# Two-layer graph network: neighbour sums, then edge attention with segment softmax

A Trainium2 kernel in raw Bass, and a series of changes to it. Each change is traced through the code, then its result is given.

The kernel runs two graph layers over N = 12500 nodes and E = 412500 edges, in tiles of T = 128 edges and groups of GT = 8 tiles. In layer 0 SP loads indices into idx, Pool gathers source rows into gbuf, Vector builds one-hot windows in oh, PE multiplies them into one half of ps_s, Vector carries sums over tile borders, and ACT copies the windows into acc0. Where the flag allows it, each of FAST bodies also handles K tiles through a count matrix: products of lo_hot and key_hot are collected in counts, multiplied with table3 into dense_ps, joined in dsum, transposed into dense_t and added to acc0b; otherwise the general loops gather every tile. Layer 1 scores the edges, finds segment maxima with scans and sums weighted messages. Each queue runs its own program, and semaphores such as oh_set, summed, acc_set, built, added, kept, dense_made, dsum_set and dsum_t order them.

## The inputs

The reference program's inputs, by name, type and shape:

~~~text
x: float32 [12500, 64]
src: int32 [412500]
dst: int32 [412500]
edge_attr_16: float32 [412500, 16]
L0_gnn_W: float32 [64, 64]
L0_gnn_b: float32 [64]
L1_gnn_W_l: float32 [64, 64]
L1_gnn_b_l: float32 [64]
L1_gnn_W_r: float32 [64, 64]
L1_gnn_b_r: float32 [64]
L1_gnn_W_e: float32 [16, 64]
L1_gnn_att: float32 [4, 16]
L1_gnn_bias: float32 [64]
L1_gnn_gamma: float32 [64]
L1_gnn_beta: float32 [64]
~~~

## The kernel

This version passes the check below. Parts that the changes do not touch are left out, as marked.

~~~python
import concourse.bass as bass
from concourse import mybir
from contextlib import ExitStack
F32 = mybir.dt.float32
BF16 = mybir.dt.bfloat16
I32 = mybir.dt.int32
I16 = mybir.dt.int16
ALU = mybir.AluOpType
ACT = mybir.ActivationFunctionType
AX = mybir.AxisListType
ENG = mybir.EngineType
N = 12500
E = 412500
C = 64
H = 4
HC = C // H
ED = 16
T = 128
GT = 8
SLOTS = 4
GE = GT * T
BODIES = -(-E // (SLOTS * GE))
GROUPS = BODIES * SLOTS
BLK = -(-(GROUPS * GT) // T)
TILES = BLK * T
NP, NJ = 125, 100
JC = 4
CHUNKS = NJ // JC
NW = N + T
CD = C + H
BIG = 1.0e38
SLOPE = 0.2
LN_EPS = 1e-5
BN_EPS = 1e-5
DEN_EPS = 1e-16
PARTS = 5
JP = NJ // PARTS
JE = 10
ENDS = NJ // JE
REAL = -(-E // T)
SLOTS0 = 3
FG = 2 * SLOTS0
K = 29
DW = 6
PIECES = [range(k, min(k + 8, K)) for k in range(0, K, 8)]
HI = -(-N // T)
FAST = -(-REAL // (FG * GT + K))
DENSE0 = FAST * FG * GT
DENSE = FAST * K
assert DENSE0 + DENSE <= TILES
def gnn_kernel(nc, x, src_cols, dst_rows, dst_cols, first_dst, last_dst, edge_rows, w0, b0, w_l, b_l, w_r, b_r, w_e,
               att, bias, gamma, beta, out):
    ctx = ExitStack()
    with ctx:
        def sb(name, shape, dt=F32):
            return ctx.enter_context(nc.sbuf_tensor(name, shape, dt))
        def pb(name, shape, dt=F32):
            return ctx.enter_context(nc.psum_tensor(name, shape, dt))
        def sem(name):
            return ctx.enter_context(nc.semaphore(name))
        def dram(name, shape, dt=F32):
            return nc.dram_tensor(name, shape, dt, kind="Internal").ap()
# ... lines 63 to 85 left out
        RING = SLOTS * GT * C + 2 * GE + HI * 3 * C // 2
# ... lines 87 to 89 left out
        for key, size in sizes.items():
            offs[key] = at
            at += size
        def piece(key):
            return ring[:, offs[key]:offs[key] + sizes[key]]
        gbuf = piece("g").rearrange("p (s t c) -> p s t c", s=SLOTS, t=GT)
# ... lines 96 to 187 left out
        def blocks(ap):
            return ap.rearrange("p (b e) -> p b e", e=T)
# ... lines 190 to 212 left out
        def acc_to(c):
            return ps_s[0:NP, c % 2, GE // 2:GE // 2 + JC * C]
# ... lines 215 to 274 left out
        N_CONST = 14
        N_W = 10 + GT
        COUNTS = -(-(NJ + 1) // GT)
        def wait(eng, s, value):
            if not isinstance(value, int) or value > 0:
                eng.wait_ge(s, value)
        def each_body(eng, body):
            body(0)
            with eng.Fori(1, BODIES - 1) as i:
                body(i)
            body(BODIES - 1)
        def behind(i, s, lag):
            g = i * SLOTS + s - lag
            if isinstance(i, int) and not 0 <= g < GROUPS:
                return None
            return g, (s - lag) % SLOTS, i + (s - lag) // SLOTS
        def chunks_of(q):
            return range(q * JP // JC, (q + 1) * JP // JC) if 0 <= q < PARTS else ()
        def in_registers(engine, row, start, count, largest):
            return nc.values_load_multi_w_load_instructions(
                row[0:1, bass.ds(start, count)], engines=[engine], min_val=0, max_val=largest,
                skip_runtime_bounds_check_because="dst holds node numbers, and the flag bounds the rest")[1]
        def tile_bases(engine, g):
            return in_registers(engine, base_row, g * GT, GT, N)
        def either(eng, engine, fast, general):
            eng.wait_ge(flags_set, 1)
            allowed = nc.values_load_multi_w_load_instructions(
                flag_i[0:1, 0:1], engines=[engine], min_val=0, max_val=1,
                skip_runtime_bounds_check_because="the flag is 0 or 1")[1][0]
            with eng.If(allowed == 1):
                fast()
            with eng.Else():
                general()
        def fast_bodies(eng, body):
            body(0)
            with eng.Fori(1, FAST - 1) as i:
                body(i)
            body(FAST - 1)
        def before_group(i, s):
            return None if isinstance(i, int) and i * FG + s == 0 else i * FG + s - 1
        def rounds(i, s):
            return i * (FG // SLOTS0) + s // SLOTS0 + 1
        block = ctx.enter_context(nc.Block())
        @block.sync
        def _(sp):
            sp.dma_start(blocks(dst_i), dst_rows.rearrange("(b p) e -> p b e", p=T)).then_inc(dst_in, 16)
            sp.dma_start(xs[:, :], x.rearrange("(p j) c -> p (j c)", j=NJ)).then_inc(x_in, 16)
            sp.dma_start(dst_t, dst_cols).then_inc(dstt_in, 16)
            sp.dma_start(first_all, first_dst.partition_broadcast(T)).then_inc(ends_in, 16)
            sp.dma_start(last_all, last_dst.partition_broadcast(T)).then_inc(ends_in, 16)
            def layer0(i, slots=range(SLOTS)):
                for s in slots:
                    wait(sp, gathered[0][s], i * (16 * GT))
                    sp.dma_start(idx[:, s, :], src_cols[:, bass.ds((i * SLOTS + s) * GT, GT)]).then_inc(idx_in[0][s], 16)
            layer0(0, range(SLOTS0))
            sp.dma_start(src_d[:], src_cols[:, DENSE0:DENSE0 + K]).then_inc(src_in, 16)
            for q in range(PARTS):
                sp.wait_ge(table_set, q + 1)
                sp.dma_start(agg_n[:, q * JP:(q + 1) * JP, :], hs3[:, q * JP:(q + 1) * JP, :]).then_inc(table_out, 16)
            sp.wait_ge(loc_set, 1)
            sp.dma_start(loc_rows.rearrange("(b p) e -> p b e", p=T), blocks(loc_b)).then_inc(loc_out, 16)
            sp.wait_ge(start_set, 1)
            for h in range(H):
                sp.dma_start(start_rows[:, h, :].rearrange("(b p) e -> p b e", p=T), blocks(start_b)).then_inc(start_out, 16)
            sp.wait_ge(xsum_set, 1)
            sp.dma_start(stage[:, 0:HI - 1, :], agg_table[0:(HI - 1) * T, :].rearrange("(h l) c -> l h c", l=T)).then_inc(stage_in, 16)
            sp.dma_start(stage[0:N - (HI - 1) * T, HI - 1, :], agg_table[(HI - 1) * T:N, :]).then_inc(stage_in, 16)
            def fast0(i):
                first, last = (isinstance(i, int) and i == at for at in (0, FAST - 1))
                for s in range(SLOTS0 if first else 0, FG):
                    slot = s % SLOTS0
                    wait(sp, gathered[0][slot], (rounds(i, s) - 1) * (16 * GT))
                    sp.dma_start(idx[:, slot, :], src_cols[:, bass.ds((i * FG + s) * GT, GT)]).then_inc(idx_in[0][slot], 16)
                    if s == SLOTS0 and not last:
                        sp.wait_ge(keys_set, i + 1)
                        sp.dma_start(src_d[:], src_cols[:, bass.ds(DENSE0 + (i + 1) * K, K)]).then_inc(src_in, 16)
            def general0():
                layer0(0, range(SLOTS0, SLOTS))
                with sp.Fori(1, BODIES - 1) as i:
                    layer0(i)
                layer0(BODIES - 1)
            either(sp, ENG.SP, lambda: fast_bodies(sp, fast0), general0)
            for c in range(CHUNKS):
                sp.wait_ge(xl_kept, c + 1)
                sp.wait_ge(xr_kept, c + 1)
                sp.dma_start(xl_n[:, c * JC:(c + 1) * JC, :], lr_keep[:, c % 2]).then_inc(lr_out[c % 2], 16)
                sp.dma_start(xr_n[:, c * JC:(c + 1) * JC], xr_parts[:, c % 2]).then_inc(lr_out[c % 2], 16)
# ... lines 362 to 364 left out
            for b in range(2):
                sp.wait_ge(lr_out[b], 32 * len(range(b, CHUNKS, 2)))
            def layer1(i):
                for s in range(SLOTS):
                    g = i * SLOTS + s
                    wait(sp, gathered[1][s], i * (16 * GT))
                    if isinstance(i, int) and i == 0:
                        sp.wait_ge(gather_done, 1)
                    sp.dma_start(idx[:, s, :], src_cols[:, bass.ds(g * GT, GT)]).then_inc(idx_in[1][s], 16)
                    bases = tile_bases(ENG.SP, g)
                    wait(sp, g_made, g - SLOTS + 1)
                    wait(sp, segmax_set, g - SLOTS + 1)
                    sp.dma_start(eat[:, s, :], edge_rows[bass.ds(g * T, T), :]).then_inc(edge_in[s], 16)
                    sp.dma_start(locr[:, s, :], loc_rows[bass.ds(g * GT, GT), :].rearrange(
                        "t e -> (t e)").partition_broadcast(T)).then_inc(edge_in[s], 16)
                    sp.dma_start(start[0:GT * H, s, 0:T], start_rows[bass.ds(g * GT, GT), :, :].rearrange(
                        "t h e -> (t h) e")).then_inc(edge_in[s], 16)
                    for t in range(GT):
                        sp.dma_start(xrw[:, s, t], xr_table[bass.ds(bases[t], T)]).then_inc(xrw_in[s], 16)
            each_body(sp, layer1)
            for q in range(PARTS):
# ... lines 386 to 390 left out
        def _(pool):
            g = nc.gpsimd
            g.iota(iota_i[:], [[1, T]], base=0, channel_multiplier=0).then_inc(consts_set, 1)
            g.iota(part_i[:], [[1, 1]], base=0, channel_multiplier=1).then_inc(consts_set, 1)
            g.iota(node_i[:], [[1, NJ + 1]], base=0, channel_multiplier=NJ).then_inc(consts_set, 1)
            g.iota(hund_i[:], [[NJ, NP + 1]], base=0, channel_multiplier=0).then_inc(consts_set, 1)
            g.iota(chan_i[:, 0:C], [[1, H], [0, HC]], base=0, channel_multiplier=0).then_inc(consts_set, 1)
            g.iota(chan_i[:, C:CD], [[1, H]], base=0, channel_multiplier=0).then_inc(consts_set, 1)
            g.memset(ones[:], 1.0).then_inc(consts_set, 1)
            g.memset(ones_b[:], 1.0).then_inc(consts_set, 1)
            g.memset(eps_ln[:], LN_EPS).then_inc(consts_set, 1)
            g.memset(eps_bn[:], BN_EPS).then_inc(consts_set, 1)
            g.memset(zeros, 0.0).then_inc(consts_set, 1)
            g.memset(web[:], 0.0).then_inc(consts_set, 1)
            g.iota(key_i[:], [[1, DW * HI]], base=0, channel_multiplier=0).then_inc(consts_set, 1)
            g.memset(zero1[:], 0.0).then_inc(consts_set, 1)
            pool.wait_ge(rows_set, 1)
            for k in range(COUNTS):
                wait(pool, counted, k - 1)
                for t in range(min(GT, NJ + 1 - k * GT)):
                    j = k * GT + t
                    g.indirect_dma_start(out=found[:, k % 2, t, :], out_offset=None, in_=dst_rows,
                                         in_offset=bass.IndirectOffsetOnAxis(ap=rowidx[:, j:j + 1], axis=0)
                                         ).then_inc(found_in[k % 2], 16)
            def gather(layer, n, s, rnd, table, ready, used, slots=SLOTS):
                wait(pool, used, n - slots + 1)
                pool.wait_ge(idx_in[layer][s], 16 * rnd)
                pool.wait_ge(*ready)
                pool.sem_inc(slot_free, 1)
                for t in range(GT):
                    g.indirect_dma_start(out=gbuf[:, s, t, :], out_offset=None, in_=table,
                                         in_offset=bass.IndirectOffsetOnAxis(ap=idx[:, s, t:t + 1], axis=0)
                                         ).then_inc(gathered[layer][s], 16)
            def gather0(n, s, rnd, slots):
                gather(0, n, s, rnd, agg_table, (table_out, 16 * PARTS), summed[0], slots)
            pool.wait_ge(counted, COUNTS)
            either(pool, ENG.Pool,
                   lambda: fast_bodies(pool, lambda i: [gather0(i * FG + s, s % SLOTS0, rounds(i, s), SLOTS0) for s in range(FG)]),
                   lambda: each_body(pool, lambda i: [gather0(i * SLOTS + s, s, i + 1, SLOTS) for s in range(SLOTS)]))
            for b in range(2):
                pool.wait_ge(lr_out[b], 32 * len(range(b, CHUNKS, 2)))
            each_body(pool, lambda i: [gather(1, i * SLOTS + s, s, i + 1, xl_table, (lr_out[0], 32 * len(range(0, CHUNKS, 2))),
                                              msg_set) for s in range(SLOTS)])
        @block.vector
        def _(dve):
            v = nc.vector
            steps = [0]
            def link(ins):
                steps[0] += 1
                ins.then_inc(v_step, 1)
                dve.wait_ge(v_step, steps[0])
# ... lines 442 to 459 left out
            v.memset(firsts[:], 0.0)
            v.memset(runmax[:], -BIG).then_inc(consts_f, 1)
            dve.wait_ge(dst_in, 16)
            v.tensor_copy(dst_f, dst_i).then_inc(dstf_set, 1)
# ... lines 464 to 477 left out
            def count(k):
                n = min(GT, NJ + 1 - k * GT)
                at = slice(k * GT, k * GT + n)
                dve.wait_ge(found_in[k % 2], sum(16 * min(GT, NJ + 1 - r * GT) for r in range(k % 2, k + 1, 2)))
                wait(dve, counted, k)
                link(v.tensor_tensor(less[:, 0:n, :], found[:, k % 2, 0:n, :],
# ... lines 484 to 501 left out
            v.scalar_tensor_tensor(hs3, hs3, 0.0, rstd[:].unsqueeze(2).to_broadcast([NP, NJ, C]),
                                   ALU.max, ALU.mult).then_inc(h_set, 1)
            count(3)
            dve.wait_ge(dstt_in, 16)
# ... lines 506 to 515 left out
            count(5)
            v.tensor_scalar(start_b, start_b, -BIG, None, ALU.mult).then_inc(start_set, 1)
            v.memset(open_[:, 0:1], 0.0)
            v.memset(alone[:, 0:1], 0.0)
# ... lines 520 to 544 left out
            link(v.tensor_tensor(chain, chain, equal_all[0:H, :], ALU.mult))
            v.tensor_scalar(chain, chain, 2 * BIG, -BIG, ALU.mult, ALU.add).then_inc(flags_set, 1)
            for k in range(9, COUNTS):
                count(k)
# ... lines 549 to 566 left out
            def onehot(layer, g, b, start=0, size=GT):
                if start == 0:
                    wait(dve, summed[layer], g - 1)
                at, tiles = bass.ds(g * GT + start, size), slice(start, start + size)
                v.tensor_tensor(oh[:, b, tiles, 0:T - 1], loc[:, at].unsqueeze(2).to_broadcast([T, size, T - 1]),
                                iota_b[:, 0:T - 1].unsqueeze(1).to_broadcast([T, size, T - 1]), ALU.is_equal)
                last = v.tensor_copy(oh[:, b, tiles, T - 1], lastm[:, at])
                if start + size == GT:
                    last.then_inc(oh_set[layer], 1)
            def windows(b, rows):
                return ps_s[0:rows, b, :].rearrange("p (t n) -> p t n", n=T)
            def carry_lasts(layer, w, b, rows):
                dve.wait_ge(summed[layer], w + 1)
                v.tensor_copy(lastsum[0:rows, b, 1:GT + 1], windows(b, rows)[:, :, T - 1])
                v.tensor_copy(lastsum[0:rows, b, 0:1], lastsum[0:rows, 1 - b, GT:GT + 1]).then_inc(lastsum_set[layer], 1)
            def carry_wide(layer, w, b, rows):
                dve.wait_ge(lastsum_set[layer], w + 1)
                v.tensor_tensor(windows(b, rows)[:, :, T - 1], windows(b, rows)[:, :, T - 1], wide[0:rows, bass.ds(w * GT, GT)],
                                ALU.mult).then_inc(firsts_set[layer], 1)
            def keeps(layer, w, b, rows, which):
                return (alone, open_)[which][0:rows, bass.ds(w * GT, GT)] if layer == 0 else keep[:, b, which, :]
            def carry_drop(layer, w, b, rows):
                if layer == 1:
                    dve.wait_ge(drop_set, w + 1)
                dve.wait_ge(lastsum_set[layer], w + 1)
                v.tensor_tensor(joined[0:rows, :], keeps(layer, w, b, rows, 1), lastsum[0:rows, b, 0:GT],
                                ALU.mult).then_inc(prior_set[layer], 1)
            def carry_own(layer, w, b, rows):
                dve.wait_ge(prior_set[layer], w + 1)
                v.tensor_tensor(joined[0:rows, :], joined[0:rows, :], windows(b, rows)[:, :, 0], ALU.add).then_inc(joined_set[layer], 1)
            def carry_scan(layer, w, b, rows):
                dve.wait_ge(joined_set[layer], w + 1)
                wait(dve, firsts_sb[layer], w)
                v.tensor_tensor_scan(firsts[0:rows, b, :], keeps(layer, w, b, rows, 0), joined[0:rows, :],
                                     firsts[0:rows, 1 - b, GT - 1:GT], ALU.mult, ALU.add).then_inc(firsts_sb[layer], 1)
            def carry_firsts(layer, w, b, rows):
                dve.wait_ge(firsts_sb[layer], w + 1)
                v.tensor_copy(windows(b, rows)[:, :, 0], firsts[0:rows, b, :]).then_inc(firsts_set[layer], 1)
            def carry0(w, b):
                def step1():
                    carry_lasts(0, w, b, C)
                    carry_wide(0, w, b, C)
                    carry_drop(0, w, b, C)
                return [step1, lambda: carry_own(0, w, b, C), lambda: carry_scan(0, w, b, C),
                        lambda: carry_firsts(0, w, b, C)]
            def split_table():
                for h in range(2):
                    at = slice(h * HI // 2, (h + 1) * HI // 2)
                    dve.wait_ge(split_a, h + 1)
                    v.tensor_tensor(stage[:, at], stage[:, at], table3[:, at, 0, :], ALU.subtract).then_inc(split_v, 1)
                for h in range(2):
                    at = slice(h * HI // 2, (h + 1) * HI // 2)
                    dve.wait_ge(split_a, h + 3)
                    dve.wait_ge(split_v, h + 1)
                    v.tensor_tensor(table3[:, at, 2, :], stage[:, at], table3[:, at, 1, :], ALU.subtract).then_inc(split_v, 1)
            def keys(i):
                dve.wait_ge(src_in, 16 * (i + 1))
                v.tensor_scalar(lo_i[:], src_d[:], T - 1, None, ALU.bitwise_and).then_inc(low_set, 1)
                v.tensor_scalar(hi_i[:], src_d[:], T.bit_length() - 1, None, ALU.arith_shift_right).then_inc(low_set, 1)
                dve.wait_ge(low_set, 2 * i + 2)
                v.tensor_copy(lo_f[:], lo_i[:])
                v.scalar_tensor_tensor(key_f[:], loc[:, bass.ds(DENSE0 + i * K, K)], float(HI), hi_i[:],
                                       ALU.mult, ALU.add).then_inc(keys_set, 1)
                dve.wait_ge(keys_set, i + 1)
            def hot(i, k):
                wait(dve, built, i * K + k - (1 if k > 0 else 0))
                v.tensor_scalar(lo_hot[:, k % 2, :], iota_b[:], lo_f[:, k:k + 1], None, ALU.is_equal)
                v.tensor_scalar(key_hot[:, k % 2, :], iota_k[:], key_f[:, k:k + 1], None, ALU.is_equal).then_inc(hot_set, 1)
            def add_first(i, k, place):
                to = counts[:, bass.ds(place, HI)]
                if k == 0:
                    dve.wait_ge(zeroed, i + 1)
                    dve.wait_ge(zeroed_v, i + 1)
                dve.wait_ge(built, i * K + k + 1)
                wait(dve, kept, i * K + k)
                wait(dve, added, i * K + k)
                v.tensor_tensor(to, to, built_to[k % 2][:, 0, 0:HI], ALU.add).then_inc(added, 1)
            def dense_rows(i):
                dve.wait_ge(part_set, i + 1)
                v.tensor_tensor(part3, dense_ps[:, 1, :], part3, ALU.add).then_inc(half_set, 1)
                dve.wait_ge(half_set, i + 1)
                wait(dve, dsum_t, i)
                v.tensor_tensor(dsum[:, C:2 * C], dense_ps[:, 0, :], part3, ALU.add).then_inc(dsum_set, 1)
            def dense_add(i):
                first = in_registers(ENG.DVE, base_row, DENSE0 + i * K, 1, N)[0]
                to = acc0b[:, bass.ds(first, T)]
                dve.wait_ge(acc_zero, 1)
                wait(dve, dense_set, i)
                dve.wait_ge(dsum_t, i + 1)
                v.tensor_tensor(to, to, dense_t[C:2 * C, :], ALU.add).then_inc(dense_set, 1)
            def clear():
                v.memset(counts_w[:, T * HI // 4:], 0.0).then_inc(zeroed_v, 1)
            def fast0(i):
                last = isinstance(i, int) and i == FAST - 1
                for s in range(FG):
                    piece = PIECES[s] if s < len(PIECES) else ()
                    if piece:
                        places = in_registers(ENG.DVE, place_row, i * K + piece[0], len(piece), (T - DW) * HI)
                    w = before_group(i, s)
                    steps = carry0(w, (s - 1) % 2) if w is not None else []
                    for r in range(max(6, len(piece))):
                        if r < len(steps):
                            steps[r]()
                        if r in (4, 5) and not (last and s == FG - 1):
                            onehot(0, i * FG + s + 1, (s + 1) % 2, (r - 4) * GT // 2, GT // 2)
                        if r < len(piece):
                            add_first(i, piece[r], places[r])
                            if piece[r] + 2 < K:
                                hot(i, piece[r] + 2)
                    if s == len(PIECES):
                        dense_rows(i)
                        if not last:
                            clear()
                            keys(i + 1)
                            hot(i + 1, 0)
                            hot(i + 1, 1)
                        dense_add(i)
            def fast_loop():
                split_table()
                keys(0)
                onehot(0, 0, 0)
                dve.wait_ge(split_v, 4)
                clear()
                hot(0, 0)
                hot(0, 1)
                fast_bodies(dve, fast0)
                for step in carry0(FAST * FG - 1, 1):
                    step()
                dve.wait_ge(dense_set, FAST)
                dve.sem_inc(dense_done, 1)
            def layer0(i, s):
                n, w = behind(i, s, 0), behind(i, s, 1)
                if n is not None:
                    onehot(0, n[0], s % 2)
                if w is not None:
                    for step in carry0(w[0], w[1] % 2):
                        step()
            def general_loop():
                each_body(dve, lambda i: [layer0(i, s) for s in range(SLOTS)])
                layer0(BODIES, 0)
                dve.sem_inc(dense_done, 1)
            either(dve, ENG.DVE, fast_loop, general_loop)
# ... lines 709 to 718 left out
            def centre(q):
                at = slice(q * JP, (q + 1) * JP)
                dve.wait_ge(x1_set, (q + 1) * JP // JC)
                link(v.tensor_reduce(mean[:, at], xs3[:, at, :], AX.X, ALU.add))
                link(v.tensor_scalar(mean[:, at], mean[:, at], 1.0 / C, None, ALU.mult))
                v.tensor_tensor(hs3[:, at, :], xs3[:, at, :], mean[:, at].unsqueeze(2).to_broadcast([NP, JP, C]),
                                ALU.subtract).then_inc(cent1_set, 1)
            def variance(q):
                at = slice(q * JP, (q + 1) * JP)
                dve.wait_ge(sq1_set, q + 1)
                link(v.tensor_reduce(rstd[:, at], squares1[:, q % 2], AX.X, ALU.add))
                v.tensor_scalar(rstd[:, at], rstd[:, at], 1.0 / C, None, ALU.mult).then_inc(var_set, 1)
            def normed(q):
                at = slice(q * JP, (q + 1) * JP)
                dve.wait_ge(std_set, q + 2)
                link(v.reciprocal(rstd[:, at], rstd[:, at]))
                dve.wait_ge(cent1_set, q + 1)
                v.scalar_tensor_tensor(hs3[:, at, :], hs3[:, at, :], 0.0, rstd[:, at].unsqueeze(2).to_broadcast([NP, JP, C]),
                                       ALU.max, ALU.mult).then_inc(h_set, 1)
            def split_xr(c):
                b = c % 2
# ... lines 740 to 752 left out
                    normed(q - 1)
                for c in chunks_of(q - 2):
                    if c > 0:
                        split_xr(c - 1)
            split_xr(CHUNKS - 1)
            def one_hot_t(n, s, rnd):
                dve.wait_ge(edge_in[s], 48 * (rnd + 1))
                wait(dve, g_made, n - 1)
                v.tensor_scalar(oht[:, s % 2, :], locr[:, s, :], part_f[:, 0:1], None, ALU.is_equal).then_inc(oht_set, 1)
            link(v.tensor_tensor(cont, cont, alone[0:H, :], ALU.add))
            link(v.tensor_scalar(cont, cont, 2 * BIG, -BIG, ALU.mult, ALU.add))
            v.memset(start[:, :, T:T + 1], 0.0).then_inc(consts_f, 1)
            dve.wait_ge(consts_f, 2)
            one_hot_t(0, 0, 0)
            def layer1(i, s):
                n, y, z, w, ahead = (behind(i, s, lag) for lag in (0, 1, 2, 3, -1))
                if z is not None:
                    z, zs, zr = z
                    zb = zs % 2
                    dve.wait_ge(exp_set, z + 1)
                    v.tensor_scalar(resc[:], by_tile[:], expt[:, T:T + 1], None, ALU.mult).then_inc(resc_set, 1)
                if y is not None:
# ... lines 775 to 777 left out
                    dve.wait_ge(lt_made, y + 1)
                    v.tensor_tensor_scan(fwd[:], start[0:GT * H, ys, 0:T], lt_ps, -BIG, ALU.add, ALU.max).then_inc(fwd_set, 1)
                if w is not None:
                    w, wb = w[0], w[1] % 2
# ... lines 782 to 788 left out
                if z is not None:
                    at = bass.ds(z * GT, GT)
                    dve.wait_ge(ext_made, 2 * z + 2)
                    wait(dve, summed[1], z - 1)
                    v.tensor_tensor(keep[:, zb, 0, :], resc_ps, alone[:, at], ALU.mult).then_inc(keep_set, 1)
                    w8 = ext_ps.rearrange("p (t h) -> p t h", t=GT)
                    v.tensor_copy(msg[:, zb, :, C:CD], w8)
# ... lines 796 to 807 left out
                if y is not None:
                    dve.wait_ge(carry_set, y + 1)
                    dve.wait_ge(tails_made, y + 1)
                    v.tensor_tensor_scan(runmax[:, 1:GT + 1], chain[:, bass.ds(y * GT, GT)], tails_ps, runmax[:, 0:1],
                                         ALU.min, ALU.max).then_inc(runmax_set, 1)
                if w is not None:
                    carry_firsts(1, w, wb, CD)
                if y is not None:
                    dve.wait_ge(runmax_set, y + 1)
                    v.tensor_tensor(before[:], runmax[:, 0:GT], cont[:, bass.ds(y * GT, GT)], ALU.min).then_inc(before_set, 1)
                    dve.wait_ge(before_set, y + 1)
                    v.tensor_tensor(beforex[:].rearrange("k (t h) -> k t h", h=H), before[:].unsqueeze(2).to_broadcast([H, GT, H]),
                                    ident[0:H, 0:H].unsqueeze(1).to_broadcast([H, GT, H]), ALU.mult).then_inc(beforex_set, 1)
                if n is not None:
                    n = n[0]
                    dve.wait_ge(gathered[1][s], 16 * GT * (i + 1))
                    dve.wait_ge(g_made, n + 1)
                    v.tensor_tensor(lr, rows_to, gbuf[:, s].rearrange("p t c -> p (t c)"), ALU.add).then_inc(row_set, 1)
                if y is not None:
                    dve.wait_ge(hist_made, y + 1)
                    v.tensor_copy(hist[:], hist_ps).then_inc(hist_set, 1)
                if n is not None:
                    dve.wait_ge(row_set, n + 1)
                    v.scalar_tensor_tensor(lr, lr, SLOPE, lr, ALU.mult, ALU.max).then_inc(leaky_set, 1)
                if y is not None:
                    dve.wait_ge(hist_set, y + 1)
                    v.tensor_tensor_scan(fwd[:], start[0:GT * H, ys, 0:T], lt_ps, hist[:, 0:1], ALU.add, ALU.max).then_inc(fwdh_set, 1)
                if n is not None:
                    dve.wait_ge(leaky_set, n + 1)
                    v.tensor_tensor(lr.rearrange("p (t c) -> p t c", t=GT), lr.rearrange("p (t c) -> p t c", t=GT),
                                    att_s[:].unsqueeze(1).to_broadcast([T, GT, C]), ALU.mult).then_inc(prod_set, 1)
                if y is not None:
                    dve.wait_ge(fwdh_set, y + 1)
                    v.tensor_tensor_scan(segmax[:, ::-1], start[0:GT * H, ys, 1:T + 1][:, ::-1], fwd[:, ::-1], -BIG,
                                         ALU.add, ALU.max).then_inc(segmax_set, 1)
                if ahead is not None:
                    one_hot_t(*ahead)
# ... lines 845 to 854 left out
            def num(c):
                return ps_s[0:NP, c % 2, :].rearrange("p (k e) -> p k e", k=2)[:, :, 0:JE // 2 * CD].rearrange(
                    "p k (j d) -> p k j d", d=CD)
            def rden_of(c):
                return rden[:, c % 2].rearrange("p (k j) h -> p k j h", k=2)
# ... lines 860 to 878 left out
            def sum_squares(q):
                dve.wait_ge(sq_set, q + 1)
                v.tensor_reduce(sq_sum[:, q, :], sq[:, q % 2, :].rearrange("p (j c) -> p c j", c=C), AX.X,
                                ALU.add).then_inc(sqsum_set, 1)
# ... lines 883 to 894 left out
            def finish(q):
                at = slice(q * JP, (q + 1) * JP)
                dve.wait_ge(gelu_set, q + 1)
                v.tensor_tensor(hs3[:, at, :], y3[:, at, :], xs3[:, at, :], ALU.add).then_inc(y_done, 1)
# ... lines 899 to 906 left out
        def _(act):
# ... lines 908 to 933 left out
            a.activation(dinv[:], dinv[:], ACT.Sqrt, bias=ones[0:NP, 0:1]).then_inc(root_set, 1)
            def keep_sums(layer, w, b, rows, acc, tiles=range(GT), bases=None):
                if bases is None:
                    bases = tile_bases(ENG.Activation, w)
                act.wait_ge(firsts_set[layer], 2 * w + 2)
                for t in tiles:
                    wait(act, acc_set[layer], w * GT + t)
                    act.wait_ge(flags_set, 1)
                    a.activation(acc[:, bass.ds(bases[t], T)], ps_s[0:rows, b, t * T:(t + 1) * T],
                                 ACT.Copy).then_inc(acc_set[layer], 1)
# ... lines 944 to 946 left out
            def split_table():
                act.wait_ge(stage_in, 32)
                act.wait_ge(loc_out, 16)
                act.wait_ge(start_out, 16 * H)
                for k in range(2):
                    for h in range(2):
                        at = slice(h * HI // 2, (h + 1) * HI // 2)
                        wait(act, split_v, h + 1 if k == 1 else 0)
                        a.activation(table3[:, at, k, :], stage[:, at], ACT.Copy).then_inc(split_a, 1)
            def clear():
                a.activation(counts_w[:, 0:T * HI // 4], zero1[:, 0:1].to_broadcast([T, T * HI // 4]), ACT.Copy).then_inc(zeroed, 1)
            def keep_counts(i, k, place):
                if k == 0:
                    act.wait_ge(zeroed, i + 1)
                    act.wait_ge(zeroed_v, i + 1)
                wait(act, kept, i * K + k)
                act.wait_ge(built, i * K + k + 1)
                act.wait_ge(flags_set, 1)
                a.activation(counts[:, bass.ds(place + HI, (DW - 1) * HI)], built_to[k % 2][:, 1, 0:(DW - 1) * HI],
                             ACT.Copy).then_inc(kept, 1)
            def dense_part(i):
                act.wait_ge(dense_made, i + 1)
                wait(act, dsum_t, i)
                a.activation(part3, dense_ps[:, 2, :], ACT.Copy).then_inc(part_set, 1)
            def fast0(i):
                last = isinstance(i, int) and i == FAST - 1
                for s in range(FG):
                    w = before_group(i, s)
                    piece = PIECES[s] if s < len(PIECES) else ()
                    if piece:
                        places = in_registers(ENG.Activation, place_row, i * K + piece[0], len(piece), (T - DW) * HI)
                    if w is not None:
                        bases = tile_bases(ENG.Activation, w)
                    for r in range(GT + 3):
                        if r < len(piece):
                            keep_counts(i, piece[r], places[r])
                        if w is not None and r >= 3:
                            keep_sums(0, w, (s - 1) % 2, C, acc0, [r - 3], bases)
                    if s == len(PIECES):
                        dense_part(i)
                        if not last:
                            clear()
            def fast_loop():
                split_table()
                act.wait_ge(split_v, 4)
                clear()
                fast_bodies(act, fast0)
                keep_sums(0, FAST * FG - 1, 1, C, acc0)
                act.wait_ge(acc_set[0], FAST * FG * GT)
                act.sem_inc(gather_done, 1)
            def layer0(i, s):
                w = behind(i, s, 1)
                if w is not None:
                    keep_sums(0, w[0], w[1] % 2, C, acc0)
            def general_loop():
                each_body(act, lambda i: [layer0(i, s) for s in range(SLOTS)])
                layer0(BODIES, 0)
                act.wait_ge(acc_set[0], GROUPS * GT)
                act.sem_inc(gather_done, 1)
            either(act, ENG.Activation, fast_loop, general_loop)
            def square(q):
                act.wait_ge(cent1_set, q + 1)
                wait(act, var_set, q)
                a.activation(squares1[:, q % 2].rearrange("p j c -> p (j c)"), hs[:, q * JP * C:(q + 1) * JP * C],
                             ACT.Square).then_inc(sq1_set, 1)
            def root(q):
                at = slice(q * JP, (q + 1) * JP)
                act.wait_ge(var_set, q + 2)
                a.activation(rstd[:, at], rstd[:, at], ACT.Sqrt, bias=eps_ln[:, 0:1]).then_inc(std_set, 1)
            def turned(c):
                act.wait_ge(h1_t, c + 1)
                wait(act, lr_ps, c - 1)
                a.activation(h_turn[0:C, c % 2].rearrange("p k q -> p (k q)"), ps_s[0:C, c % 2, 0:JC * NP],
                             ACT.Copy).then_inc(h1t_set, 1)
# ... lines 1021 to 1062 left out
        def _(pe):
# ... lines 1064 to 1070 left out
            def turn_rows(c, to):
                for k in range(JC):
                    last = m.transpose(ps_s[0:C, c % 2, k * NP:(k + 1) * NP], hs3[:, c * JC + k, :], ident[0:NP, 0:NP])
                last.then_inc(to, 1)
            pe.wait_ge(rows_set, 1)
            pe.wait_ge(h_set, 1)
            for c in range(CHUNKS + 1):
# ... lines 1078 to 1080 left out
                if c > 0:
# ... lines 1082 to 1086 left out
                    last.then_inc(lin_ps, 1)
            def sums(layer, g, b, rows, rows_of, tiles=range(GT)):
                if tiles[0] == 0:
                    pe.wait_ge(oh_set[layer], g + 1)
                    wait(pe, acc_set[layer], (g - 1) * GT)
                for t in tiles:
                    last = m.matmul(ps_s[0:rows, b, t * T:(t + 1) * T], rows_of(t), oh[:, b, t, :], start=True, stop=True)
                if tiles[-1] == GT - 1:
                    last.then_inc(summed[layer], 1)
            def layer0(i, s):
                pe.wait_ge(gathered[0][s], 16 * GT * (i + 1))
                sums(0, i * SLOTS + s, s % 2, C, lambda t: gbuf[:, s, t, :])
            def build(i, k):
                pe.wait_ge(hot_set, i * K + k + 1)
                for s in (added, kept):
                    wait(pe, s, i * K + k - (1 if k > 0 else 0))
                if k == 1:
                    wait(pe, dense_set, i)
                m.matmul(built_to[k % 2][:, 0, 0:HI], lo_hot[:, k % 2, :], key_hot[:, k % 2, 0:HI], start=True, stop=True)
                m.matmul(built_to[k % 2][:, 1, 0:(DW - 1) * HI], lo_hot[:, k % 2, :], key_hot[:, k % 2, HI:DW * HI],
                         start=True, stop=True).then_inc(built, 1)
            def dense(i):
                by_hi = counts.rearrange("p (d h) -> p h d", h=HI)
                pe.wait_ge(added, i * K + K)
                pe.wait_ge(kept, i * K + K)
                for h in range(HI):
                    last = m.matmul(dense_ps.rearrange("p k c -> p (k c)"), by_hi[:, h, :], table3[:, h].rearrange("p k c -> p (k c)"),
                                    start=(h == 0), stop=(h == HI - 1))
                last.then_inc(dense_made, 1)
            def dense_turn(i):
                pe.wait_ge(consts_f, 1)
                pe.wait_ge(dsum_set, i + 1)
                m.transpose(dense_t, dsum[:], ident[:]).then_inc(dsum_t, 1)
            def fast0(i):
                for s in range(FG):
                    piece = PIECES[s] if s < len(PIECES) else ()
                    for r in range(max(GT // 2, len(piece))):
                        if r < len(piece):
                            build(i, piece[r])
                        if r == 0:
                            pe.wait_ge(gathered[0][s % SLOTS0], 16 * GT * rounds(i, s))
                        if r < GT // 2:
                            sums(0, i * FG + s, s % 2, C, lambda t: gbuf[:, s % SLOTS0, t, :], range(2 * r, 2 * r + 2))
                    if s == len(PIECES) - 1:
                        dense(i)
                    elif s == len(PIECES):
                        dense_turn(i)
            either(pe, ENG.PE, lambda: fast_bodies(pe, fast0), lambda: each_body(pe, lambda i: [layer0(i, s) for s in range(SLOTS)]))
            pe.wait_ge(gather_done, 1)
            pe.wait_ge(dense_done, 1)
            def product(d):
                pe.wait_ge(h1t_set, d + 1)
                wait(pe, xl_kept, d - 1)
                wait(pe, xr_kept, d - 1)
                for k in range(JC):
                    last = m.matmul(ps_g[0:NP, d % 2, k * 2 * C:(k + 1) * 2 * C], h_turn[:, d % 2, k, :], wlr[:], start=True, stop=True)
                last.then_inc(lr_ps, 1)
            pe.wait_ge(ones_row, 1)
# ... lines 1145 to 1159 left out
            def layer1(i, s):
# ... lines 1161 to 1167 left out
                if z is not None:
# ... lines 1169 to 1174 left out
                    pe.wait_ge(resc_set, z + 1)
                    m.matmul(resc_ps, by_chan[:], resc[:], start=True, stop=True).then_inc(ext_made, 1)
                if n is not None:
                    n = n[0]
# ... lines 1179 to 1182 left out
                if y is not None:
                    pe.wait_ge(consts_f, 1)
                    pe.wait_ge(tails_set, y + 1)
                    m.matmul(tails_ps, by_head[:], tails[:], start=True, stop=True).then_inc(tails_made, 1)
                if n is not None:
                    pe.wait_ge(consts_f, 1)
# ... lines 1189 to 1195 left out
                if y is not None:
                    pe.wait_ge(consts_f, 1)
                    pe.wait_ge(beforex_set, y + 1)
                    m.matmul(hist_ps, beforex[:], ones[0:H, 0:1], start=True, stop=True).then_inc(hist_made, 1)
                if z is not None:
                    pe.wait_ge(msg_set, z + 1)
# ... lines 1202 to 1222 left out
_INS = ["x", "src_cols", "dst_rows", "dst_cols", "first_dst", "last_dst", "edge_rows", "L0_gnn_W", "L0_gnn_b", "L1_gnn_W_l",
        "L1_gnn_b_l", "L1_gnn_W_r", "L1_gnn_b_r", "L1_gnn_W_e", "L1_gnn_att", "L1_gnn_bias", "L1_gnn_gamma", "L1_gnn_beta"]
def lay_out(inputs):
    import numpy as _np
    def tiles(a, pad):
        padded = _np.full((TILES * T,) + a.shape[1:], pad, a.dtype)
        padded[:E] = a
        return padded.reshape((TILES, T) + a.shape[1:])
# ... lines 1231 to 1238 left out
def kernel(**inputs):
# ... lines 1240 to 1245 left out
    for name in _INS:
        a = laid[name]
        arrays[f"in_{name}_dram"] = a
        args.append(nc.dram_tensor(f"in_{name}_dram", a.shape, _mybir.dt.from_np(a.dtype), kind="ExternalInput").ap())
    args.append(nc.dram_tensor("out_dram", (N, C), F32, kind="ExternalOutput").ap())
# ... lines 1251 to 1254 left out
~~~

## The check

Each version is built for the chip and then run in the instruction-level simulator with its race detector on. The run must end, and the outputs must be finite and agree with the reference within bounds. A version can fail by a data race (a PSUM bank conflict among them), a semaphore race, a deadlock, NaN or inf, wrong values, a read of memory that it has not written, or a refusal by the build. The simulator fills memory that was never written with NaN and refuses most reads of bytes that still belong to an earlier tile.

## Change 1, to the kernel above

~~~diff
--- before.py
+++ after.py
@@ -692,6 +692,8 @@
                 fast_bodies(dve, fast0)
                 for step in carry0(FAST * FG - 1, 1):
                     step()
+                dense_rows(FAST - 1)
+                dense_add(FAST - 1)
                 dve.wait_ge(dense_set, FAST)
                 dve.sem_inc(dense_done, 1)
             def layer0(i, s):
@@ -759,8 +761,6 @@
                 dve.wait_ge(edge_in[s], 48 * (rnd + 1))
                 wait(dve, g_made, n - 1)
                 v.tensor_scalar(oht[:, s % 2, :], locr[:, s, :], part_f[:, 0:1], None, ALU.is_equal).then_inc(oht_set, 1)
-            link(v.tensor_tensor(cont, cont, alone[0:H, :], ALU.add))
-            link(v.tensor_scalar(cont, cont, 2 * BIG, -BIG, ALU.mult, ALU.add))
             v.memset(start[:, :, T:T + 1], 0.0).then_inc(consts_f, 1)
             dve.wait_ge(consts_f, 2)
             one_hot_t(0, 0, 0)
~~~

The Vector queue calls dense_rows(FAST - 1) and dense_add(FAST - 1) after its last group's carry steps, and the two operations that rewrite cont ahead of layer 1 are removed. Two things are to be checked: whether each body's dense_t is added into acc0b exactly once, and whether cont holds the bounds that the ALU.min into before needs.

`fast0` with i = FAST - 1 = 41 already calls `dense_rows(i)` and `dense_add(i)` at s = 4, and PE issues `dense_turn(41)` once. The second `dense_add` therefore adds the same dense_t into acc0b again. The removed lines joined alone to cont and mapped 0 and 1 to -BIG and BIG; without them ALU.min clips the running maximum at a raw flag. Both are faults of value, but the Vector queue meets another ahead of them.

The second `dense_rows(41)` adds dense_ps[:, 1, :] into part3 and lifts half_set from 42 to 43. `dve.wait_ge(half_set, i + 1)` asks for 42, which the first call supplied, and `wait(dve, dsum_t, i)` asks for 41, also met. part3 is part of what the transpose of dsum takes: `dense_part` waits for dsum_t before refilling it.

The next operation, into dsum[:, C:2 * C], thus reads part3 with nothing ordering it behind the write just issued. The Trainium skill's VectorE page says the DRAIN does not make such a same-engine read safe, so the read of dsum races.

Verdict: it fails with a data race.

Result: the version failed with a data race.

~~~text
RaceCondition: Single-core race (core 0)
READ(dsum) without proper synchronization with prior op WRITE(dsum) which is DVE instruction #6874, but this READ is only synchronized with DVE instructions through #6872.
Prior Instruction I-4852 : DVE TensorTensor wait:S[part_set]>=42 out=[dt.float32@dsum_set:[[128, 128], [1, 64]]] in=[dt.float32@ps_g_set+64:[[1024, 128], [1, 64]], dt.float32@dsum_set:[[128, 128], [1, 64]]] op=AluOpType.add  update:S[half_set]++1
Current Instruction I-4855 : DVE TensorTensor wait:S[dsum_t]>=41 out=[dt.float32@dsum_set+64:[[128, 128], [1, 64]]] in=[dt.float32@ps_g_set:[[1024, 128], [1, 64]], dt.float32@dsum_set:[[128, 128], [1, 64]]] op=AluOpType.add  update:S[dsum_set]++1
~~~

## Change 2, to the kernel above

~~~diff
--- before.py
+++ after.py
@@ -313,7 +313,7 @@
         def before_group(i, s):
             return None if isinstance(i, int) and i * FG + s == 0 else i * FG + s - 1
         def rounds(i, s):
-            return i * (FG // SLOTS0) + s // SLOTS0 + 1
+            return i * (FG // SLOTS) + s // SLOTS + 1
         block = ctx.enter_context(nc.Block())
         @block.sync
         def _(sp):
@@ -322,12 +322,11 @@
             sp.dma_start(dst_t, dst_cols).then_inc(dstt_in, 16)
             sp.dma_start(first_all, first_dst.partition_broadcast(T)).then_inc(ends_in, 16)
             sp.dma_start(last_all, last_dst.partition_broadcast(T)).then_inc(ends_in, 16)
-            def layer0(i, slots=range(SLOTS)):
-                for s in slots:
+            def layer0(i):
+                for s in range(SLOTS):
                     wait(sp, gathered[0][s], i * (16 * GT))
                     sp.dma_start(idx[:, s, :], src_cols[:, bass.ds((i * SLOTS + s) * GT, GT)]).then_inc(idx_in[0][s], 16)
-            layer0(0, range(SLOTS0))
-            sp.dma_start(src_d[:], src_cols[:, DENSE0:DENSE0 + K]).then_inc(src_in, 16)
+            layer0(0)
             for q in range(PARTS):
                 sp.wait_ge(table_set, q + 1)
                 sp.dma_start(agg_n[:, q * JP:(q + 1) * JP, :], hs3[:, q * JP:(q + 1) * JP, :]).then_inc(table_out, 16)
@@ -340,16 +339,13 @@
             sp.dma_start(stage[:, 0:HI - 1, :], agg_table[0:(HI - 1) * T, :].rearrange("(h l) c -> l h c", l=T)).then_inc(stage_in, 16)
             sp.dma_start(stage[0:N - (HI - 1) * T, HI - 1, :], agg_table[(HI - 1) * T:N, :]).then_inc(stage_in, 16)
             def fast0(i):
-                first, last = (isinstance(i, int) and i == at for at in (0, FAST - 1))
-                for s in range(SLOTS0 if first else 0, FG):
-                    slot = s % SLOTS0
-                    wait(sp, gathered[0][slot], (rounds(i, s) - 1) * (16 * GT))
-                    sp.dma_start(idx[:, slot, :], src_cols[:, bass.ds((i * FG + s) * GT, GT)]).then_inc(idx_in[0][slot], 16)
-                    if s == SLOTS0 and not last:
-                        sp.wait_ge(keys_set, i + 1)
-                        sp.dma_start(src_d[:], src_cols[:, bass.ds(DENSE0 + (i + 1) * K, K)]).then_inc(src_in, 16)
+                for s in range(SLOTS if isinstance(i, int) and i == 0 else 0, FG):
+                    wait(sp, gathered[0][s % SLOTS], (rounds(i, s) - 1) * (16 * GT))
+                    sp.dma_start(idx[:, s % SLOTS, :], src_cols[:, bass.ds((i * FG + s) * GT, GT)]).then_inc(idx_in[0][s % SLOTS], 16)
+                    if s == SLOTS:
+                        wait(sp, keys_set, i)
+                        sp.dma_start(src_d[:], src_cols[:, bass.ds(DENSE0 + i * K, K)]).then_inc(src_in, 16)
             def general0():
-                layer0(0, range(SLOTS0, SLOTS))
                 with sp.Fori(1, BODIES - 1) as i:
                     layer0(i)
                 layer0(BODIES - 1)
~~~

Layer 0's fast path counts rounds by SLOTS, the SP queue fills idx over SLOTS slots, and src_d's first load moves into the SP loop. Two things are to be checked: whether SP, Pool and PE agree on the idx slot and round of every group, and whether each src_d load lands between keys of the body before and keys of its own.

SP loads groups 0 to 3 into idx slots 0 to 3. At s = 4 of body 0 it waits for gathered[0][0] at (rounds(0, 4) - 1) * 128 = 128, then loads group 4 into slot 0, which takes idx_in[0][0] to 32. For body 1, s = 0, `rounds` gives 1 * (6 // 4) + 0 + 1 = 2, so the wait is for 128 again: a body of six groups advances the count by one.

Group 0's gathers alone supply that 128, and Pool issued them once idx_in[0][0] had reached 16. Group 6's load therefore writes idx[:, 0, :] with no wait behind group 4's load. The Trainium skill's DMA page states that two DMAs on one queue are not ordered, so the writes race.

Pool and PE also still use s % SLOTS0, so group 3 reads slot 0, not 3. That is met later: group 3 needs summed[0] >= 1, behind `keys(0)` and its src_d load, while SP needs only groups 0 and 1 gathered. src_d holds: load i waits for keys_set i, and `keys(i)` for src_in 16 * (i + 1).

Verdict: it fails with a data race.

Result: the version failed with a data race.

~~~text
RaceCondition: Single-core race (core 0)
WRITE(idx) without proper synchronization with prior op WRITE(idx) that updates idx0_in0 to 32, but this WRITE only waited on idx0_in0 >= 16. Both are SDMA packets (numbered per (queue, engine) ring, over the whole run, in the order their producers registered them): prior is packets on HWDGE queue of SP (qSPDynamicHW) engines 0,1,2,3,4,5,6,7,8,9,10,11,12,13,14,15 (#21 on engine 0); current is packets on HWDGE queue of SP (qSPDynamicHW) engines 0,1,2,3,4,5,6,7,8,9,10,11,12,13,14,15 (#24 on engine 0): same ring (engine 0), but no packet from #21 up to (not including) #24 carries DMB or WB, and a [cut]
[cut]
~~~

## Change 3, to the kernel above

~~~diff
--- before.py
+++ after.py
@@ -673,14 +673,14 @@
                             add_first(i, piece[r], places[r])
                             if piece[r] + 2 < K:
                                 hot(i, piece[r] + 2)
-                    if s == len(PIECES):
-                        dense_rows(i)
-                        if not last:
-                            clear()
-                            keys(i + 1)
-                            hot(i + 1, 0)
-                            hot(i + 1, 1)
-                        dense_add(i)
+                    if s == len(PIECES) and not last:
+                        keys(i + 1)
+                        hot(i + 1, 0)
+                        hot(i + 1, 1)
+                dense_rows(i)
+                if not last:
+                    clear()
+                dense_add(i)
             def fast_loop():
                 split_table()
                 keys(0)
@@ -977,15 +977,14 @@
                         places = in_registers(ENG.Activation, place_row, i * K + piece[0], len(piece), (T - DW) * HI)
                     if w is not None:
                         bases = tile_bases(ENG.Activation, w)
-                    for r in range(GT + 3):
+                    for r in range(max(GT // 2 + 3, len(piece))):
                         if r < len(piece):
                             keep_counts(i, piece[r], places[r])
-                        if w is not None and r >= 3:
-                            keep_sums(0, w, (s - 1) % 2, C, acc0, [r - 3], bases)
-                    if s == len(PIECES):
-                        dense_part(i)
-                        if not last:
-                            clear()
+                        if w is not None and 3 <= r < GT // 2 + 3:
+                            keep_sums(0, w, (s - 1) % 2, C, acc0, range(2 * r - 6, 2 * r - 4), bases)
+                dense_part(i)
+                if not last:
+                    clear()
             def fast_loop():
                 split_table()
                 act.wait_ge(split_v, 4)
@@ -1105,11 +1104,13 @@
                 m.matmul(built_to[k % 2][:, 0, 0:HI], lo_hot[:, k % 2, :], key_hot[:, k % 2, 0:HI], start=True, stop=True)
                 m.matmul(built_to[k % 2][:, 1, 0:(DW - 1) * HI], lo_hot[:, k % 2, :], key_hot[:, k % 2, HI:DW * HI],
                          start=True, stop=True).then_inc(built, 1)
-            def dense(i):
+            def dense(i, between):
                 by_hi = counts.rearrange("p (d h) -> p h d", h=HI)
                 pe.wait_ge(added, i * K + K)
                 pe.wait_ge(kept, i * K + K)
                 for h in range(HI):
+                    if h == HI // 4:
+                        between()
                     last = m.matmul(dense_ps.rearrange("p k c -> p (k c)"), by_hi[:, h, :], table3[:, h].rearrange("p k c -> p (k c)"),
                                     start=(h == 0), stop=(h == HI - 1))
                 last.then_inc(dense_made, 1)
@@ -1117,20 +1118,21 @@
                 pe.wait_ge(consts_f, 1)
                 pe.wait_ge(dsum_set, i + 1)
                 m.transpose(dense_t, dsum[:], ident[:]).then_inc(dsum_t, 1)
+            def gathered_sums(i, s, tiles):
+                if tiles[0] == 0:
+                    pe.wait_ge(gathered[0][s % SLOTS0], 16 * GT * rounds(i, s))
+                sums(0, i * FG + s, s % 2, C, lambda t: gbuf[:, s % SLOTS0, t, :], tiles)
             def fast0(i):
-                for s in range(FG):
-                    piece = PIECES[s] if s < len(PIECES) else ()
+                for s, piece in enumerate(PIECES):
                     for r in range(max(GT // 2, len(piece))):
                         if r < len(piece):
                             build(i, piece[r])
-                        if r == 0:
-                            pe.wait_ge(gathered[0][s % SLOTS0], 16 * GT * rounds(i, s))
                         if r < GT // 2:
-                            sums(0, i * FG + s, s % 2, C, lambda t: gbuf[:, s % SLOTS0, t, :], range(2 * r, 2 * r + 2))
-                    if s == len(PIECES) - 1:
-                        dense(i)
-                    elif s == len(PIECES):
-                        dense_turn(i)
+                            gathered_sums(i, s, range(2 * r, 2 * r + 2))
+                dense(i, lambda: gathered_sums(i, len(PIECES), range(GT)))
+                dense_turn(i)
+                for s in range(len(PIECES) + 1, FG):
+                    gathered_sums(i, s, range(GT))
             either(pe, ENG.PE, lambda: fast_bodies(pe, fast0), lambda: each_body(pe, lambda i: [layer0(i, s) for s in range(SLOTS)]))
             pe.wait_ge(gather_done, 1)
             pe.wait_ge(dense_done, 1)
~~~

The dense rows' evacuation and addition move to the end of each body, ACT keeps two tiles per step, and PE issues one group's sums inside dense. Two things are to be checked: whether the partial sums in dense_ps survive the start=True matmuls issued by between, and whether the waits on dense_made, part_set, dsum_set and dsum_t can all be met in the new order.

`dense` accumulates HI = 98 matmuls into dense_ps with start only at h = 0. At h = 24 `between` issues group 4's eight matmuls, each with start=True, into half 0 of ps_s. By the Trainium skill's PSUM page such a matmul clears the written-bits of the 2 KiB bank it writes and of no other. A half of ps_s is 8 * 128 fp32, two whole banks, and in the kernel above group 4's sums already follow `dense` without waiting for a reader of dense_ps. dense_ps therefore lies elsewhere and keeps accumulating.

`between` needs oh_set 6i + 5 and acc_set 8 * (6i + 3), both given in slot 3 of Vector and ACT. It brings summed[0] to 6i + 5, which is what Vector's slot 5 needs for group 4's carry and the next `onehot`. Slot 4's `hot(i + 1, 0)` needs built at 29 * (i + 1), complete before `dense`.

ACT's slot 5 then keeps group 4 and reaches `dense_part`; dense_made follows h = 97. part_set frees `dense_rows`, dsum_set frees `dense_turn`, dsum_t frees `dense_add`. Group 5's sums come after, and none of these waits needs them.

Verdict: it passes the check.

Result: the version passed the check.

## Change 4, on top of change 3

~~~diff
--- before.py
+++ after.py
@@ -42,7 +42,9 @@
 FG = 2 * SLOTS0
 K = 29
 DW = 6
-PIECES = [range(k, min(k + 8, K)) for k in range(0, K, 8)]
+COUNTED = 4
+PIECES = [range(K * s // COUNTED, K * (s + 1) // COUNTED) for s in range(COUNTED)]
+LATE = 3
 HI = -(-N // T)
 FAST = -(-REAL // (FG * GT + K))
 DENSE0 = FAST * FG * GT
@@ -632,6 +634,7 @@
                 wait(dve, built, i * K + k - (1 if k > 0 else 0))
                 v.tensor_scalar(lo_hot[:, k % 2, :], iota_b[:], lo_f[:, k:k + 1], None, ALU.is_equal)
                 v.tensor_scalar(key_hot[:, k % 2, :], iota_k[:], key_f[:, k:k + 1], None, ALU.is_equal).then_inc(hot_set, 1)
+            half = counts_w[:, T * HI // 4:].bitcast(BF16)
             def add_first(i, k, place):
                 to = counts[:, bass.ds(place, HI)]
                 if k == 0:
@@ -654,8 +657,11 @@
                 wait(dve, dense_set, i)
                 dve.wait_ge(dsum_t, i + 1)
                 v.tensor_tensor(to, to, dense_t[C:2 * C, :], ALU.add).then_inc(dense_set, 1)
-            def clear():
-                v.memset(counts_w[:, T * HI // 4:], 0.0).then_inc(zeroed_v, 1)
+            def clear(first=False):
+                if first:
+                    v.memset(half, 0.0).then_inc(zeroed_v, 1)
+                else:
+                    v.tensor_scalar(half, half, 0.0, None, ALU.mult).then_inc(zeroed_v, 1)
             def fast0(i):
                 last = isinstance(i, int) and i == FAST - 1
                 for s in range(FG):
@@ -686,7 +692,7 @@
                 keys(0)
                 onehot(0, 0, 0)
                 dve.wait_ge(split_v, 4)
-                clear()
+                clear(first=True)
                 hot(0, 0)
                 hot(0, 1)
                 fast_bodies(dve, fast0)
@@ -975,13 +981,19 @@
                     piece = PIECES[s] if s < len(PIECES) else ()
                     if piece:
                         places = in_registers(ENG.Activation, place_row, i * K + piece[0], len(piece), (T - DW) * HI)
+                    early = s == 0 or s == len(PIECES) + 1
+                    late = 0 if early or (isinstance(w, int) and w == 0) else LATE
+                    turn = [] if w is None else [(w - 1, s % 2, t) for t in range(GT - late, GT)] + [
+                        (w, (s - 1) % 2, t) for t in range(GT if s >= len(PIECES) else GT - LATE)]
                     if w is not None:
-                        bases = tile_bases(ENG.Activation, w)
-                    for r in range(max(GT // 2 + 3, len(piece))):
+                        bases = in_registers(ENG.Activation, base_row, w * GT - late, len(turn), N)
+                    for r in range(max(len(piece), late, len(turn) - late + 3)):
                         if r < len(piece):
                             keep_counts(i, piece[r], places[r])
-                        if w is not None and 3 <= r < GT // 2 + 3:
-                            keep_sums(0, w, (s - 1) % 2, C, acc0, range(2 * r - 6, 2 * r - 4), bases)
+                        at = r if r < late else r - 3 + late
+                        if (r < late or r >= 3) and at < len(turn):
+                            g, b, t = turn[at]
+                            keep_sums(0, g, b, C, acc0, [t], {t: bases[at]})
                 dense_part(i)
                 if not last:
                     clear()
@@ -1124,11 +1136,11 @@
                 sums(0, i * FG + s, s % 2, C, lambda t: gbuf[:, s % SLOTS0, t, :], tiles)
             def fast0(i):
                 for s, piece in enumerate(PIECES):
-                    for r in range(max(GT // 2, len(piece))):
+                    for r in range(max(LATE + GT // 2, len(piece))):
                         if r < len(piece):
                             build(i, piece[r])
-                        if r < GT // 2:
-                            gathered_sums(i, s, range(2 * r, 2 * r + 2))
+                        if 0 <= r - LATE < GT // 2:
+                            gathered_sums(i, s, range(2 * (r - LATE), 2 * (r - LATE) + 2))
                 dense(i, lambda: gathered_sums(i, len(PIECES), range(GT)))
                 dense_turn(i)
                 for s in range(len(PIECES) + 1, FG):
~~~

PIECES becomes four near-equal pieces, ACT keeps a group's last LATE tiles one slot later, and clear zeroes half by a multiplication after its first call. Two things are to be checked: whether every tile is kept once, with its own base, before sums overwrites it in ps_s, and whether half is all zeros after every clear.

With LATE = 3, ACT's slots 1 to 3 keep tiles 5 to 7 of group w - 1 and tiles 0 to 4 of w. Slot 4 keeps 5 to 7 of w - 1 and all of w, slot 5 all of w, slot 0 tiles 0 to 4 of w. Where w is 0 nothing is left over, and the call after the loop takes group 251 whole. bases starts at `w * GT - late`, the flat index of turn's first entry, so each tile gets its own base.

`sums` starts group g at acc_set (g - 1) * 8, so group g - 2 has been kept before its half is rewritten. PE starts sums at r = 3, behind the three builds whose `keep_counts` precede the late tiles on ACT, so the count is reached.

half is zeroed by memset before the loop. Later it holds finite counts from one-hot products, and 0.0 times a finite value is zero. Each later `clear` follows `dense_rows`, whose part_set follows dense_made, and `dense` waited for added and kept at (i + 1) * 29. Every writer and reader of counts has then finished, so half is all zeros.

Verdict: it passes the check.

Result: the version passed the check.

## Change 5, on top of change 4

~~~diff
--- before.py
+++ after.py
@@ -981,22 +981,17 @@
                     piece = PIECES[s] if s < len(PIECES) else ()
                     if piece:
                         places = in_registers(ENG.Activation, place_row, i * K + piece[0], len(piece), (T - DW) * HI)
-                    early = s == 0 or s == len(PIECES) + 1
-                    late = 0 if early or (isinstance(w, int) and w == 0) else LATE
-                    turn = [] if w is None else [(w - 1, s % 2, t) for t in range(GT - late, GT)] + [
-                        (w, (s - 1) % 2, t) for t in range(GT if s >= len(PIECES) else GT - LATE)]
                     if w is not None:
-                        bases = in_registers(ENG.Activation, base_row, w * GT - late, len(turn), N)
-                    for r in range(max(len(piece), late, len(turn) - late + 3)):
+                        bases = tile_bases(ENG.Activation, w)
+                    for r in range(GT + 3):
                         if r < len(piece):
                             keep_counts(i, piece[r], places[r])
-                        at = r if r < late else r - 3 + late
-                        if (r < late or r >= 3) and at < len(turn):
-                            g, b, t = turn[at]
-                            keep_sums(0, g, b, C, acc0, [t], {t: bases[at]})
-                dense_part(i)
-                if not last:
-                    clear()
+                        if w is not None and r >= 3:
+                            keep_sums(0, w, (s - 1) % 2, C, acc0, [r - 3], bases)
+                    if s == len(PIECES):
+                        dense_part(i)
+                        if not last:
+                            clear()
             def fast_loop():
                 split_table()
                 act.wait_ge(split_v, 4)
@@ -1013,6 +1008,7 @@
                 each_body(act, lambda i: [layer0(i, s) for s in range(SLOTS)])
                 layer0(BODIES, 0)
                 act.wait_ge(acc_set[0], GROUPS * GT)
+                act.wait_ge(stage_in, 32)
                 act.sem_inc(gather_done, 1)
             either(act, ENG.Activation, fast_loop, general_loop)
             def square(q):
~~~

ACT again keeps all tiles of a group in one slot, dense_part and ACT's clear move to s == len(PIECES), and general_loop waits on stage_in. Two things are to be checked: whether every acc_set count that PE needs before dense_made comes from a keep_sums issued ahead of dense_part, and whether build and sums can proceed under the new order of keep_counts and keep_sums.

PE's last sums before dense_made belong to group 6i + 4, issued by `between`, and ask for acc_set 8 * (6i + 3): groups up to 6i + 2. ACT keeps group 6i + 2 in slot 3 and 6i + 3 in slot 4, and `dense_part(i)` stands after slot 4's loop. Slot 4's keeps need firsts_set from Vector's slot 4, hence summed[0] at 6i + 4, reached before `dense`. So nothing that `dense` needs lies behind `dense_part`. Slot 5 keeps group 6i + 4, which `between` has summed, and `dense_rows` at the end of Vector's body finds part_set.

In a slot, r = 0 to 2 hold only `keep_counts`; from r = 3 `keep_counts` precedes tile r - 3. Those tiles wait for w's firsts_set, issued at Vector's r = 3 behind `add_first` of piece[2], which PE builds at r = 2. `build` of piece[r] asks kept only through piece[r - 2]. The sums of slot s ask for groups through w - 1, wholly kept in ACT's slot s - 1.

ACT's `clear` follows dense_made. stage_in reaches 32 from two loads that SP issues ahead of either branch, so the new wait ends.

Verdict: it passes the check.

Result: the version passed the check.

## Change 6, to the kernel above

~~~diff
--- before.py
+++ after.py
@@ -1118,20 +1118,24 @@
                 pe.wait_ge(dsum_set, i + 1)
                 m.transpose(dense_t, dsum[:], ident[:]).then_inc(dsum_t, 1)
             def fast0(i):
+                first = isinstance(i, int) and i == 0
                 for s in range(FG):
                     piece = PIECES[s] if s < len(PIECES) else ()
                     for r in range(max(GT // 2, len(piece))):
                         if r < len(piece):
                             build(i, piece[r])
+                            if piece[r] == 0 and not first:
+                                dense_turn(i - 1)
                         if r == 0:
                             pe.wait_ge(gathered[0][s % SLOTS0], 16 * GT * rounds(i, s))
                         if r < GT // 2:
                             sums(0, i * FG + s, s % 2, C, lambda t: gbuf[:, s % SLOTS0, t, :], range(2 * r, 2 * r + 2))
                     if s == len(PIECES) - 1:
                         dense(i)
-                    elif s == len(PIECES):
-                        dense_turn(i)
-            either(pe, ENG.PE, lambda: fast_bodies(pe, fast0), lambda: each_body(pe, lambda i: [layer0(i, s) for s in range(SLOTS)]))
+            def fast_loop():
+                fast_bodies(pe, fast0)
+                dense_turn(FAST - 1)
+            either(pe, ENG.PE, fast_loop, lambda: each_body(pe, lambda i: [layer0(i, s) for s in range(SLOTS)]))
             pe.wait_ge(gather_done, 1)
             pe.wait_ge(dense_done, 1)
             def product(d):
~~~

PE issues the transpose of a body's dense rows after the next body's first build, and the last one after the loop. Two things are to be checked: whether dense_rows has finished reading dense_ps before any PE write that shares its bytes, and whether PE reaches dense_turn without needing Vector work queued behind dense_add's wait on dsum_t.

Between `dense(i)` and `dense_turn(i)` PE now issues the sums of groups 4 and 5 and `build(i + 1, 0)`. In the kernel above `dense` already writes dense_ps while group 3's windows in half 1 of ps_s await their carry, and group 4's sums rewrite half 0 without waiting for `dense_rows`; dense_ps is thus apart from ps_s. `build(i + 1, 0)` waits for hot_set 29 * (i + 1) + 1. That `hot` stands behind `dense_rows(i)` on Vector's strict FIFO and increments on completion, so dense_ps has been read. Later PE writes follow `pe.wait_ge(dsum_set, i + 1)`. dense_t and built_to[0] are already live together, since k = 0 has no wait on dense_set.

Vector parks in `dense_add(i)` for dsum_t i + 1. PE's way there needs oh_set 6i + 6, from `onehot` in Vector's slot 4, acc_set 8 * (6i + 4), kept in ACT's slot 4, and hot_set. None of these needs Vector work behind `dense_add`. k = 1 waits for dense_set, but after the transpose. Bodies 1 to 41 turn 0 to 40, and the last call turns 41, so dsum_t reaches 42.

Verdict: it passes the check.

Result: the version passed the check.
